# A change to a kernel

A Trainium2 kernel in Tile for eight cores. Each change is traced through the code before it is run; then its result is given, and at the end why.

## The inputs

From the reference program:

~~~python
kernel_name = 'mk_decoder_postln_d1_seqx_r4_b427f4'
~~~

The reference program's inputs, by name, type and shape, before any split over the cores:

~~~text
x: bfloat16 [64, 128, 256]
ctx_1024: bfloat16 [64, 128, 256]
L0_attn_B_w: bfloat16 [64, 256]
L0_attn_C_w: bfloat16 [256, 64]
L0_attn_gate_w: bfloat16 [256, 256]
L0_attn_gate_b: bfloat16 [256]
L0_attn_log_decay: bfloat16 [256]
L0_xattn_w_sim: bfloat16 [768]
L0_xattn_b_sim: bfloat16 [1]
L0_xattn_W_qv: bfloat16 [1024, 256]
L0_xattn_b_qv: bfloat16 [256]
L0_ffn_router_w: bfloat16 [8, 256]
L0_ffn_experts_bias: bfloat16 [8]
L0_ffn_w1: bfloat16 [8, 256, 512]
L0_ffn_w3: bfloat16 [8, 256, 512]
L0_ffn_w2: bfloat16 [8, 512, 256]
L0_ffn_sw1: bfloat16 [1, 256, 512]
L0_ffn_sw3: bfloat16 [1, 256, 512]
L0_ffn_sw2: bfloat16 [1, 512, 256]
~~~

## The kernel

This version passes the check below.

~~~python
import concourse.bass as bass
import concourse.tile as tile
from concourse import mybir
from concourse.masks import make_identity
BF = mybir.dt.bfloat16
F32 = mybir.dt.float32
F32R = mybir.dt.float32r
I32 = mybir.dt.int32
AF = mybir.ActivationFunctionType
ALU = mybir.AluOpType
AX = mybir.AxisListType
ET = mybir.EngineType
NB, L, D, H, E = 8, 128, 256, 512, 8
G = 2
NG = NB // G
NT = 23
CAP = NB * L
DUMMY = 1024
PARTS = [0, 2, 4, 6, 7, 8]
NQ = len(PARTS) - 1
NJ = NQ * 8
EARLY = 2
LAG = 2
RANKS = [list(range(8))]
def input_shard_spec():
    ax = ("core_a", "core_b", "hbm")
    return {"x": (ax, None, None), "ctx_1024": (ax, None, None)}
def kernel(tc, ins, outs):
    nc = tc.nc
    x, ctx, out = ins["x"], ins["ctx_1024"], outs[0]
    from contextlib import ExitStack
    with ExitStack() as es:
        es.enter_context(nc.allow_low_precision("bf16 matmuls"))
        es.enter_context(nc.allow_non_contiguous_dma("small weights"))
        cst = es.enter_context(tc.tile_pool(name="cst", bufs=1))
        fk = es.enter_context(tc.tile_pool(name="fk", bufs=3))
        sm = es.enter_context(tc.tile_pool(name="sm", bufs=4))
        wk_scope = ExitStack()
        wk = wk_scope.enter_context(tc.tile_pool(name="wk", bufs=3))
        pmm = es.enter_context(tc.tile_pool(name="pmm", bufs=5, space=bass.MemoryType.PSUM))
        ptr = es.enter_context(tc.tile_pool(name="ptr", bufs=2, space=bass.MemoryType.PSUM))
        pwm = es.enter_context(tc.tile_pool(name="pwm", bufs=1, space=bass.MemoryType.PSUM))
        warmed = pwm.tile([128, 512], F32, name="warmed")
        def warm(lhsT, rhs):
            nc.tensor.matmul(warmed[:], lhsT, rhs, start=True, stop=True)
        blk = ExitStack()
        blk.enter_context(tc.block(name="tokens", schedule_with_timeline_sim=True))
        nc.scalar.preload_act_table_set("exp_and_others")
        ident = cst.tile([128, 128], BF, name="ident")
        make_identity(nc, ident[:])
        mhalf = cst.tile([128, NB], F32, name="mhalf")
        nc.vector.memset(mhalf[:], -0.5)
        x_tok = cst.tile([128, NB, D], BF, name="x_tok")
        c_tok = cst.tile([128, NB, D], BF, name="c_tok")
        bw = cst.tile([64, D], BF, name="bw")
        cw_ = cst.tile([128, 2, 64], BF, name="cw_")
        vecs = cst.tile([8, 128], BF, name="vecs")
        gw = cst.tile([128, 2, D], BF, name="gw")
        gbr = cst.tile([1, D], BF, name="gbr")
        wqv = cst.tile([128, 8, D], BF, name="wqv")
        bqv = cst.tile([1, D], BF, name="bqv")
        rw = cst.tile([8, D], BF, name="rw")
        eb = cst.tile([1, E], BF, name="eb")
        def load_xc(g, eng):
            s = slice(g * G, (g + 1) * G)
            nc.sync.dma_start(out=x_tok[:, s, :], in_=x[s, :, :].rearrange("b t d -> t b d"))
            eng.dma_start(out=c_tok[:, s, :], in_=ctx[s, :, :].rearrange("b t d -> t b d"))
        nc.scalar.dma_start(out=vecs[6:8, :], in_=ins["L0_attn_log_decay"][:].rearrange("(k p) -> k p", p=128))
        nc.scalar.dma_start(out=vecs[0:6, :], in_=ins["L0_xattn_w_sim"][:].rearrange("(k p) -> k p", p=128))
        load_xc(0, nc.scalar)
        nc.sync.dma_start(out=bw[:], in_=ins["L0_attn_B_w"][:, :])
        nc.sync.dma_start(out=cw_[:], in_=ins["L0_attn_C_w"][:, :].rearrange("(k p) s -> p k s", p=128))
        nc.sync.dma_start(out=gw[:], in_=ins["L0_attn_gate_w"][:, :].rearrange("(k p) d -> p k d", p=128))
        nc.gpsimd.dma_start(out=gbr[:], in_=ins["L0_attn_gate_b"][:].rearrange("(o d) -> o d", o=1))
        nc.gpsimd.dma_start(out=bqv[:], in_=ins["L0_xattn_b_qv"][:].rearrange("(o d) -> o d", o=1))
        nc.gpsimd.dma_start(out=rw[:], in_=ins["L0_ffn_router_w"][:, :])
        nc.gpsimd.dma_start(out=eb[:], in_=ins["L0_ffn_experts_bias"][:].rearrange("(o d) -> o d", o=1))
        load_xc(1, nc.sync)
        nc.sync.dma_start(out=wqv[:], in_=ins["L0_xattn_W_qv"][:, :].rearrange("(k p) d -> p k d", p=128))
        load_xc(2, nc.sync)
        load_xc(3, nc.sync)
        s1 = cst.tile([128, 2, H], BF, name="s1")
        s3 = cst.tile([128, 2, H], BF, name="s3")
        s2 = cst.tile([128, 4, D], BF, name="s2")
        nc.sync.dma_start(out=s1[:], in_=ins["L0_ffn_sw1"][0].rearrange("(k p) h -> p k h", p=128))
        nc.sync.dma_start(out=s3[:], in_=ins["L0_ffn_sw3"][0].rearrange("(k p) h -> p k h", p=128))
        nc.sync.dma_start(out=s2[:], in_=ins["L0_ffn_sw2"][0].rearrange("(k p) h -> p k h", p=128))
        xg = tc.dram_tile([E * CAP + DUMMY, D], BF, name="xg")
        yb = tc.dram_tile([E * CAP + DUMMY, D], BF, name="yb")
        zr = cst.tile([128, 2 * D], BF, name="zr")
        nc.vector.memset(zr[:], 0.0)
        for _ in range(14):
            warm(ident[:], zr[:])
        xgz = xg[:, :].rearrange("(a p r) d -> p a (r d)", p=128, r=2)
        for a in range(0, 36, 18):
            nc.sync.dma_start(out=xgz[:, a:a + 18], in_=zr[:, None, :].to_broadcast([128, 18, 2 * D]))
        w1 = cst.tile([128, E, 2, H], BF, name="w1")
        w3 = cst.tile([128, E, 2, H], BF, name="w3")
        w2 = cst.tile([128, E, 4, D], BF, name="w2")
        for e in range(E):
            nc.sync.dma_start(out=w1[:, e], in_=ins["L0_ffn_w1"][e].rearrange("(k p) h -> p k h", p=128))
            nc.sync.dma_start(out=w3[:, e], in_=ins["L0_ffn_w3"][e].rearrange("(k p) h -> p k h", p=128))
            nc.sync.dma_start(out=w2[:, e], in_=ins["L0_ffn_w2"][e].rearrange("(k p) h -> p k h", p=128))
        identf = cst.tile([128, 128], F32, name="identf")
        nc.vector.tensor_copy(identf[:], ident[:])
        identr = cst.tile([128, 128], F32R, name="identr")
        nc.vector.tensor_copy(identr[:], ident[:])
        ones = cst.tile([128, 128], BF, name="ones")
        nc.vector.memset(ones[:], 1.0)
        pv = ptr.tile([128, 8], BF, tag="t", name="pv")
        nc.tensor.transpose(pv[:], vecs[:], ident[0:8, 0:8])
        vf = cst.tile([128, 8], F32, name="vf")
        nc.vector.tensor_copy(vf[:], pv[:])
        dec = cst.tile([128, 2], F32, name="dec")
        nc.scalar.activation(dec[:], vf[:, 6:8], AF.Tanh, scale=0.5)
        nc.vector.tensor_scalar(dec[:], dec[:], 0.5, 0.5, ALU.mult, ALU.add)
        d0 = cst.tile([128, 2, L], F32, name="d0")
        nc.vector.tensor_copy(d0[:], dec[:, :, None].to_broadcast([128, 2, L]))
        nc.vector.memset(d0[:, :, 0:1], 0.0)
        d1 = cst.tile([128, 2, L], F32, name="d1")
        nc.gpsimd.memset(d1[:], 0.0)
        nc.gpsimd.memset(d1[:, :, 0:1], 1.0)
        W = cst.tile([128, 2, L], F32, name="W")
        nc.vector.tensor_tensor_scan(W[:].rearrange("p a b -> p (a b)"), d0[:].rearrange("p a b -> p (a b)"), d1[:].rearrange("p a b -> p (a b)"), 0.0, ALU.mult, ALU.add)
        pw = pmm.tile([128, 2, 128], F32, tag="mm", name="pw")
        for k in range(2):
            nc.tensor.transpose(pw[:, k], W[:, k], identf[:])
        WT = cst.tile([128, G, D], F32, name="WT")
        for b in range(G):
            nc.vector.tensor_copy(WT[:, b], pw[:].rearrange("p a b -> p (a b)"))
        U = cst.tile([128, 128], BF, name="U")
        nc.gpsimd.memset(U[:], 1.0)
        nc.gpsimd.affine_select(U[:], U[:], [[1, 128]], ALU.is_gt, 0.0, base=0, channel_multiplier=-1)
        Ur = cst.tile([128, 128], F32R, name="Ur")
        nc.vector.tensor_copy(Ur[:], U[:])
        w2b = cst.tile([128, 2, 128], BF, name="w2b")
        nc.vector.tensor_copy(w2b[:], vf[:, 2:4, None].to_broadcast([128, 2, 128]))
        gwT = cst.tile([128, 2, D], F32R, name="gwT")
        for k in range(2):
            pt = ptr.tile([128, 2, 128], BF, tag="t", name="pt")
            for m in range(2):
                nc.tensor.transpose(pt[:, m, :], gw[:, m, k * 128:(k + 1) * 128], ident[:])
            nc.vector.tensor_copy(gwT[:, k, :], pt[:].rearrange("p a b -> p (a b)"))
        cT = cst.tile([64, D], BF, name="cT")
        pt = ptr.tile([64, 2, 128], BF, tag="t", name="pt2")
        for m in range(2):
            nc.tensor.transpose(pt[:, m, :], cw_[:, m, :], ident[:])
        nc.vector.tensor_copy(cT[:], pt[:].rearrange("p a b -> p (a b)"))
        M = cst.tile([128, 2, D], F32R, name="M")
        pm = pmm.tile([128, 2, D], F32, tag="mm", name="pm")
        for k in range(2):
            nc.tensor.matmul(pm[:, k, :], bw[:, k * 128:(k + 1) * 128], cT[:], start=True, stop=True)
        nc.vector.tensor_scalar(M[:], pm[:], 0.5, None, ALU.mult)
        rT = cst.tile([128, 2, E], F32R, name="rT")
        pt = ptr.tile([128, 2, E], BF, tag="t", name="pt3")
        for k in range(2):
            nc.tensor.transpose(pt[:, k, :], rw[:, k * 128:(k + 1) * 128], ident[0:8, 0:8])
        nc.vector.tensor_copy(rT[:], pt[:])
        s2h = cst.tile([128, 4, D], BF, name="s2h")
        nc.gpsimd.tensor_scalar(s2h[:], s2[:], 0.5, None, ALU.mult)
        ii = cst.tile([128, 32], I32, name="ii")
        nc.gpsimd.iota(ii[:], pattern=[[1, 32]], base=0, channel_multiplier=0)
        iof = cst.tile([128, 32], F32, name="iof")
        nc.vector.tensor_copy(iof[:], ii[:])
        io128 = cst.tile([NJ, 32], F32, name="io128")
        nc.vector.tensor_scalar(io128[:], iof[0:NJ, :], 128.0, None, ALU.mult)
        drow = cst.tile([1, 24], F32, name="drow")
        nc.vector.tensor_scalar(drow[:], iof[0:1, 0:24], 128.0, float(E * CAP - 16 * 128), ALU.mult, ALU.add)
        pt = pmm.tile([128, E], F32, tag="mm", name="pt4")
        nc.tensor.matmul(pt[:], ones[0:1, :], eb[:], start=True, stop=True)
        pe_ = pt
        pt = pmm.tile([128, D], F32, tag="mm", name="pt5")
        nc.tensor.matmul(pt[:], ones[0:1, :], bqv[:], start=True, stop=True)
        bqb = cst.tile([128, D], F32, name="bqb")
        nc.vector.tensor_copy(bqb[:], pt[:])
        ebb = cst.tile([128, E], F32, name="ebb")
        nc.vector.tensor_copy(ebb[:], pe_[:])
        ej = cst.tile([NJ, 1], I32, name="ej")
        nc.gpsimd.iota(ej[:], pattern=[[1, 1]], base=0, channel_multiplier=1)
        nc.vector.tensor_scalar(ej[:], ej[:], 7, None, ALU.bitwise_and)
        ejb = cst.tile([NJ, 2], BF, name="ejb")
        nc.vector.tensor_copy(ejb[:, 0:1], ej[:])
        nc.vector.memset(ejb[:, 1:2], 1.0)
        erow = cst.tile([NJ, 1], F32, name="erow")
        nc.vector.tensor_scalar(erow[:], ejb[:, 0:1], float(CAP), None, ALU.mult)
        TS = cst.tile([NJ, NJ], BF, name="TS")
        TE = cst.tile([NJ, NJ], BF, name="TE")
        TP = cst.tile([NJ, NJ], BF, name="TP")
        for t, lo, hi in ((TS, 1, 8), (TE, 0, 7), (TP, 8, 8)):
            nc.gpsimd.memset(t[:], 1.0)
            nc.gpsimd.affine_select(t[:], t[:], [[1, NJ]], ALU.is_ge, 0.0, base=-lo, channel_multiplier=-1)
            nc.gpsimd.affine_select(t[:], t[:], [[-1, NJ]], ALU.is_ge, 0.0, base=hi, channel_multiplier=1)
        nc.vector.tensor_tensor(TP[:], TP[:], TS[:], ALU.subtract)
        x2r = cst.tile([128, NB, D], F32R, name="x2r")
        x2 = cst.tile([128, NB, D], BF, name="x2")
        x2T = cst.tile([128, 2, NB, 128], BF, name="x2T")
        base = cst.tile([128, NB, D], F32, name="base")
        cm = cst.tile([128, NB, E], BF, name="cm")
        addr = cst.tile([128, NB, 2], I32, name="addr")
        cw = cst.tile([128, NB, 2], F32, name="cw")
        scat = []
        def transpose_in(src, evac):
            pt = ptr.tile([128, 2, G, 128], BF, tag="t", name="ptx")
            for k in range(2):
                for b in range(G):
                    nc.tensor.transpose(pt[:, k, b, :], src(b)[:, k * 128:(k + 1) * 128], ident[:])
            evac(pt)
        def layer_norm(pr, dst, n):
            st = sm.tile([128, n, 6], F32, name="st")
            mv = sm.tile([128, n, 2], F32, name="mv")
            for b in range(n):
                nc.vector.bn_stats(st[:, b, :], pr(b))
                nc.vector.bn_aggr(mv[:, b, :], st[:, b, :])
            ve = sm.tile([128, n], F32, name="ve")
            nc.vector.tensor_scalar(ve[:], mv[:, :, 1], 1e-5, None, ALU.add)
            yield
            rs = sm.tile([128, n], F32, name="rs")
            nc.gpsimd.tensor_tensor(rs[:], ve[:], mhalf[:, 0:n], ALU.pow)
            nm = sm.tile([128, n], F32, name="nm")
            nc.vector.scalar_tensor_tensor(nm[:], mv[:, :, 0], -1.0, rs[:], ALU.mult, ALU.mult)
            yield
            for b in range(n):
                nc.scalar.activation(dst(b), pr(b), AF.Identity, bias=nm[:, b:b + 1], scale=rs[:, b:b + 1])
        def stage1(g):
            b0 = g * G
            xT = wk.tile([128, 2, G, L], F32R, name="xT")
            pt = ptr.tile([128, 2, 2, G, 128], BF, tag="t", name="ptx")
            for j, src in enumerate((x_tok, c_tok)):
                for k in range(2):
                    for b in range(G):
                        nc.tensor.transpose(pt[:, j, k, b, :], src[:, b0 + b, k * 128:(k + 1) * 128], ident[:])
            nc.scalar.copy(xT[:], pt[:, 0])
            cTx = wk.tile([128, 2, G, L], BF, name="cTx")
            nc.scalar.copy(cTx[:], pt[:, 1])
            yield
            qT = wk.tile([128, 2, G, L], BF, name="qT")
            for k in range(2):
                nc.gpsimd.tensor_scalar(qT[:, k], cTx[:, k], vf[:, 4 + k:5 + k], vf[:, k:k + 1], ALU.mult, ALU.add)
            pb = pmm.tile([128, G, D], F32, tag="mm", name="pb")
            pg = pmm.tile([128, G, D], F32, tag="mm", name="pg")
            for b in range(G):
                for k in range(2):
                    nc.tensor.matmul(pb[:, b], xT[:, k, b], M[:, k], start=k == 0, stop=k == 1)
            for b in range(G):
                for k in range(2):
                    nc.tensor.matmul(pg[:, b], xT[:, k, b], gwT[:, k], start=k == 0, stop=False)
                nc.tensor.matmul(pg[:, b], ones[0:1, :], gbr[:], start=False, stop=True)
            yield
            warm(ident[:], cTx[:].rearrange("p a b c -> p (a b c)"))
            wb = wk.tile([128, G, D], F32R, name="wb")
            nc.vector.tensor_tensor(wb[:], pb[:], WT[:], ALU.mult)
            th = wk.tile([128, G, D], F32, name="th")
            nc.scalar.activation(th[:], pg[:], AF.Tanh, scale=0.5)
            yield
            ph_ = pmm.tile([128, G, D], F32, tag="mm", name="ph_")
            nc.tensor.matmul(ph_[:].rearrange("p a b -> p (a b)"), Ur[:], wb[:].rearrange("p a b -> p (a b)"), start=True, stop=True)
            yield
            at = th
            nc.vector.scalar_tensor_tensor(at[:], th[:], 1.0, ph_[:], ALU.add, ALU.mult)
            pr = th
            nc.vector.tensor_tensor(pr[:], at[:], x_tok[:, b0:b0 + G], ALU.add)
            x1r = wk.tile([128, G, D], F32R, name="x1r")
            yield from layer_norm(lambda b: pr[:, b, :], lambda b: x1r[:, b, :], G)
            yield
            x1 = wk.tile([128, G, D], BF, name="x1")
            nc.gpsimd.tensor_copy(x1[:], x1r[:])
            x1b = wk.tile([128, G, D], F32R, name="x1b")
            yield
            x1T = wk.tile([128, 2, G, L], BF, name="x1T")
            nc.gpsimd.tensor_tensor(x1b[:], x1r[:], bqb[:, None, :].to_broadcast([128, G, D]), ALU.add)
            px = pmm.tile([128, 2, G, 128], F32, tag="mm", name="px")
            for k in range(2):
                for b in range(G):
                    nc.tensor.matmul(px[:, k, b], x1r[:, b, k * 128:(k + 1) * 128], identr[:], start=True, stop=True)
            nc.scalar.copy(x1T[:], px[:])
            warm(identr[:], wb[:].rearrange("p a b -> p (a b)"))
            yield
            ps = pmm.tile([128, G, L], F32, tag="mm", name="ps")
            for b in range(G):
                for k in range(2):
                    nc.tensor.matmul(ps[:, b], w2b[:, k], cTx[:, k, b], start=k == 0, stop=False)
                for k in range(2):
                    nc.tensor.matmul(ps[:, b], x1T[:, k, b], qT[:, k, b], start=False, stop=k == 1)
            yield
            nmx = sm.tile([128, G], F32, name="nmx")
            nc.vector.reduce_max(nmx[:], ps[:], axis=AX.X, negate=True)
            ex = wk.tile([128, G, L], BF, name="ex")
            sme = sm.tile([128, G], F32, name="sme")
            for b in range(G):
                nc.scalar.activation(ex[:, b], ps[:, b], AF.Exp, bias=nmx[:, b:b + 1], accum_out=sme[:, b:b + 1])
            warm(ident[:], x1T[:].rearrange("p a b c -> p (a b c)"))
            psm = pmm.tile([128, 512], F32, tag="mm", name="psm")
            nc.tensor.transpose(psm[0:G, 0:128], nmx[:], identf[:])
            yield
            rse = sm.tile([128, G], F32, name="rse")
            nc.vector.reciprocal(rse[:], sme[:])
            A = wk.tile([128, G, L], BF, name="A")
            for b in range(G):
                nc.scalar.activation(A[:, b], ex[:, b], AF.Copy, scale=rse[:, b:b + 1])
            mn = sm.tile([G, 1], F32, name="mn")
            nc.vector.tensor_reduce(mn[:], psm[0:G, 0:128], AX.X, ALU.min)
            er = sm.tile([G, 128], BF, name="er")
            nc.scalar.activation(er[:], psm[0:G, 0:128], AF.Exp, bias=mn[:], scale=-1.0)
            yield
            pa = ptr.tile([128, 3, 128], BF, tag="t", name="pa")
            for b in range(G):
                nc.tensor.transpose(pa[:, b], A[:, b], ident[:])
            nc.tensor.transpose(pa[:, 2, 0:G], er[:], ident[0:G, 0:G])
            AT = wk.tile([128, G * L + G], BF, name="AT")
            nc.scalar.copy(AT[:], pa[:].rearrange("p a b -> p (a b)")[:, 0:G * L + G])
            bt = AT[:, G * L:]
            yield
            ph = pmm.tile([128, 2, G, L], F32, tag="mm", name="ph")
            for b in range(G):
                for m in range(2):
                    nc.tensor.matmul(ph[:, m, b], c_tok[:, b0 + b, m * 128:(m + 1) * 128], AT[:, b * L:(b + 1) * L], start=True, stop=True)
            pc = psm[:, 128:128 + 3 * G].rearrange("p (a b) -> p a b", b=G)
            nc.tensor.matmul(pc[:, 2, :], ones[:], bt, start=True, stop=True)
            for b in range(G):
                for m in range(2):
                    nc.tensor.matmul(pc[:, m, b:b + 1], x1[:, b, m * 128:(m + 1) * 128], bt[:, b:b + 1], start=True, stop=True)
            yield
            hqT = wk.tile([128, 2, G, L], BF, name="hqT")
            nc.scalar.copy(hqT[:], ph[:])
            rb = sm.tile([128, G], F32, name="rb")
            nc.vector.reciprocal(rb[:], pc[:, 2, :])
            hc = sm.tile([128, 2, G], F32, name="hc")
            nc.vector.tensor_tensor(hc[:], pc[:, 0:2, :], rb[:, None, :].to_broadcast([128, 2, G]), ALU.mult)
            xhc = wk.tile([128, 2, G, L], BF, name="xhc")
            for m in range(2):
                for b in range(G):
                    nc.scalar.activation(xhc[:, m, b], x1T[:, m, b], AF.Copy, scale=hc[:, m, b:b + 1])
            xhq = wk.tile([128, 2, G, L], BF, name="xhq")
            nc.vector.tensor_tensor(xhq[:], x1T[:], hqT[:], ALU.mult)
            yield
            warm(ident[:], hqT[:].rearrange("p a b c -> p (a b c)"))
            pz = pmm.tile([128, G, D], F32, tag="mm", name="pz")
            for b in range(G):
                nc.tensor.matmul(pz[:, b], identr[:], x1b[:, b], start=True, stop=False)
                for i, f in ((0, x1T), (3, xhc), (1, hqT), (2, xhq)):
                    for k in range(2):
                        nc.tensor.matmul(pz[:, b], f[:, k, b], wqv[:, 2 * i + k], start=False, stop=(i == 2 and k == 1))
            bs = slice(b0, b0 + G)
            yield
            yield from layer_norm(lambda b: pz[:, b, :], lambda b: x2r[:, b0 + b, :], G)
            yield
            nc.gpsimd.tensor_copy(x2[:, bs], x2r[:, bs])
            p2 = pmm.tile([128, 2, G, 128], F32, tag="mm", name="p2")
            for k in range(2):
                for b in range(G):
                    nc.tensor.matmul(p2[:, k, b], x2r[:, b0 + b, k * 128:(k + 1) * 128], identr[:], start=True, stop=True)
            x2Tr = wk.tile([128, 2, G, 128], F32R, name="x2Tr")
            nc.scalar.copy(x2Tr[:], p2[:])
            yield
            nc.gpsimd.tensor_copy(x2T[:, :, bs, :], x2Tr[:])
            warm(identr[:], x2Tr[:].rearrange("p a b c -> p (a b c)"))
            pl = pmm.tile([128, G, E], F32, tag="mm", name="pl")
            for b in range(G):
                for k in range(2):
                    nc.tensor.matmul(pl[:, b], x2Tr[:, k, b], rT[:, k], start=k == 0, stop=k == 1)
            yield
            lg = sm.tile([128, G, E], F32, name="lg")
            nc.vector.tensor_tensor(lg[:], pl[:], ebb[:, None, :].to_broadcast([128, G, E]), ALU.add)
            t8 = sm.tile([128, G, 8], F32, name="t8")
            i8 = sm.tile([128, G, 8], mybir.dt.uint32, name="i8")
            for b in range(G):
                nc.vector.max(t8[:, b], lg[:, b])
                nc.vector.max_index(i8[:, b], t8[:, b], lg[:, b])
            i8f = sm.tile([128, G, 2], F32, name="i8f")
            nc.vector.tensor_copy(i8f[:], i8[:, :, 0:2])
            oh = sm.tile([128, G, 2, E], F32, name="oh")
            nc.vector.tensor_tensor(oh[:], iof[:, None, None, 0:E].to_broadcast([128, G, 2, E]), i8f[:, :, :, None].to_broadcast([128, G, 2, E]), ALU.is_equal)
            mk = sm.tile([128, G, E], BF, name="mk")
            nc.vector.tensor_tensor(mk[:], oh[:, :, 0], oh[:, :, 1], ALU.add)
            for b in range(G):
                if b0 + b == 0:
                    nc.gpsimd.tensor_copy(cm[:, 0], mk[:, 0])
                else:
                    nc.gpsimd.tensor_tensor(cm[:, b0 + b], cm[:, b0 + b - 1], mk[:, b], ALU.add)
            yield
            pp = pmm.tile([128, G, E], F32, tag="mm", name="pp")
            for b in range(G):
                nc.tensor.matmul(pp[:, b], U[:], mk[:, b], start=True, stop=b0 + b == 0)
                if b0 + b > 0:
                    nc.tensor.matmul(pp[:, b], ones[:], cm[:, b0 + b - 1], start=False, stop=True)
            yield
            at_ = sm.tile([128, G, 2, E], F32, name="at_")
            nc.vector.tensor_tensor(at_[:], oh[:], pp[:, :, None, :].to_broadcast([128, G, 2, E]), ALU.mult)
            ad = sm.tile([128, G, 2], F32, name="ad")
            nc.vector.reduce_sum(ad[:], at_[:], axis=AX.X)
            nc.vector.scalar_tensor_tensor(addr[:, bs], i8f[:], float(CAP), ad[:], ALU.mult, ALU.add)
            df = sm.tile([128, G], F32, name="df")
            nc.vector.tensor_tensor(df[:], t8[:, :, 0], t8[:, :, 1], ALU.subtract)
            tw = sm.tile([128, G], F32, name="tw")
            nc.scalar.activation(tw[:], df[:], AF.Tanh, scale=0.5)
            nc.gpsimd.tensor_scalar(cw[:, bs, 0], tw[:], 0.5, 0.5, ALU.mult, ALU.add)
            nc.gpsimd.tensor_scalar(cw[:, bs, 1], tw[:], -0.5, 0.5, ALU.mult, ALU.add)
            for b in range(G):
                for k in range(2):
                    i = nc.gpsimd.indirect_dma_start(
                        out=xg[:, :], out_offset=bass.IndirectOffsetOnAxis(ap=addr[:, b0 + b, k:k + 1], axis=0),
                        in_=x2[:, b0 + b, :], in_offset=None)
                    for j in scat:
                        tc.declare_no_dep(i.ins, j.ins, reason="scatters of distinct (token, expert) slots write distinct rows")
                    scat.append(i)
        def shared(b, silu):
            p1 = pmm.tile([128, 4, 128], F32, tag="mm", name="p1")
            p3 = pmm.tile([128, 4, 128], F32, tag="mm", name="p3")
            for p, w in ((p1, s1), (p3, s3)):
                for h in range(4):
                    for k in range(2):
                        nc.tensor.matmul(p[:, h], w[:, k, h * 128:(h + 1) * 128], x2T[:, k, b], start=k == 0, stop=k == 1)
            yield
            hh = fk.tile([128, 4, 128], BF, name="hh")
            if silu:
                sg = fk.tile([128, 4, 128], BF, name="sg")
                nc.scalar.activation(sg[:], p1[:], AF.Silu)
                yield
                nc.vector.tensor_tensor(hh[:], sg[:], p3[:], ALU.mult)
            else:
                tg = fk.tile([128, 4, 128], F32, name="tg", bufs=2)
                nc.scalar.activation(tg[:], p1[:], AF.Tanh, scale=0.5)
                yield
                nc.vector.scalar_tensor_tensor(tg[:], tg[:], 1.0, p1[:], ALU.add, ALU.mult)
                nc.vector.tensor_tensor(hh[:], tg[:], p3[:], ALU.mult)
            yield
            py = pmm.tile([128, D], F32, tag="mm", name="py")
            for h in range(4):
                nc.tensor.matmul(py[:], hh[:, h], (s2 if silu else s2h)[:, h], start=h == 0, stop=False)
            nc.tensor.matmul(py[:], identr[:], x2r[:, b], start=False, stop=True)
            yield
            nc.scalar.copy(base[:, b], py[:])
        def tile_list():
            pn = pmm.tile([NJ, 4], F32, tag="mm", name="pn")
            cmq = sm.tile([128, NQ, E], BF, name="cmq")
            for q in range(NQ):
                nc.vector.tensor_copy(cmq[:, q], cm[:, PARTS[q + 1] - 1])
            nc.tensor.matmul(pn[:, 0:1], cmq[:].rearrange("p q e -> p (q e)"), ones[:, 0:1], start=True, stop=True)
            ni = sm.tile([NJ, 1], I32, name="ni")
            nc.vector.tensor_scalar(ni[:], pn[:, 0:1], 127.0, None, ALU.add)
            nc.vector.tensor_scalar(ni[:], ni[:], 7, None, ALU.arith_shift_right)
            nt = sm.tile([NJ, 1], BF, name="nt")
            nc.vector.tensor_copy(nt[:], ni[:])
            po = pmm.tile([NJ, 4], F32, tag="mm", name="po")
            for i, t in enumerate((TS, TE, TP)):
                nc.tensor.matmul(po[:, i:i + 1], t[:], nt[:], start=True, stop=True)
            se = sm.tile([NJ, 3], F32, name="se")
            nc.vector.tensor_copy(se[:], po[:, 0:3])
            at2 = sm.tile([NJ, 1], F32, name="at2")
            nc.vector.scalar_tensor_tensor(at2[:], se[:, 2:3], 128.0, erow[:], ALU.mult, ALU.add)
            ge = sm.tile([NJ, 24], F32, name="ge")
            nc.vector.tensor_scalar(ge[:], iof[0:NJ, 0:24], se[:, 0:1], None, ALU.is_ge)
            inT = sm.tile([NJ, 24], BF, name="inT")
            nc.vector.scalar_tensor_tensor(inT[:], iof[0:NJ, 0:24], se[:, 1:2], ge[:], ALU.is_lt, ALU.mult)
            rm = sm.tile([NJ, 24], BF, name="rm")
            nc.vector.scalar_tensor_tensor(rm[:], io128[:, 0:24], at2[:], inT[:], ALU.add, ALU.mult)
            pt_ = pmm.tile([1, 3, 24], F32, tag="mm", name="pt_")
            nc.tensor.matmul(pt_[:, 2], ejb[:, 1:2], inT[:], start=True, stop=True)
            nc.tensor.matmul(pt_[:, 0], ejb[:, 0:1], inT[:], start=True, stop=True)
            nc.tensor.matmul(pt_[:, 1], ejb[:, 1:2], rm[:], start=True, stop=True)
            tab = cst.tile([1, 2, 24], I32, name="tab")
            vd = sm.tile([1, 24], F32, name="vd")
            nc.vector.tensor_scalar(vd[:], pt_[:, 2], -1.0, 1.0, ALU.mult, ALU.add)
            nc.vector.tensor_tensor(vd[:], vd[:], drow[:], ALU.mult)
            nc.vector.tensor_copy(tab[:, 0], pt_[:, 0])
            nc.vector.tensor_tensor(tab[:, 1], vd[:], pt_[:, 1], ALU.add)
            return tab
        def chain(g):
            yield from stage1(g)
            if g < EARLY:
                for b in range(G):
                    yield from shared(g * G + b, False)
        def interleave(run):
            tick = 0
            while run:
                for item in list(run):
                    if item[0] <= tick and next(item[1], run) is run:
                        run.remove(item)
                tick += 1
        interleave([(LAG * g, chain(g)) for g in range(NG)])
        tab = tile_list()
        interleave([(2 * i, shared(b, True)) for i, b in enumerate(range(EARLY * G, NB))])
        blk.close()
        wk_scope.close()
        eregs, rregs = [], []
        why = "values computed by tile_list always lie in range"
        for i0 in range(0, 24, 4):
            n = min(4, NT - i0)
            _, v = nc.values_load_multi_w_load_instructions(tab[0:1, 0, i0:i0 + n], engines=[ET.PE], min_val=0, max_val=E - 1, skip_runtime_bounds_check_because=why)
            eregs += v
            _, v = nc.values_load_multi_w_load_instructions(tab[0:1, 1, i0:i0 + n], engines=[ET.SP], min_val=0, max_val=E * CAP + DUMMY - 128, skip_runtime_bounds_check_because=why)
            rregs += v
        INFO = mybir.DependencyInfo(mybir.DependencyClass.Sync, mybir.DependencyReason.DATA)
        stores, gathers = [], []
        def load_tile(i):
            xt = fk.tile([128, D], BF, name="xt", bufs=5)
            ld = nc.sync.dma_start(out=xt[:], in_=xg[bass.ds(rregs[i], 128), :])
            for s in scat:
                tc.add_manual_dep(ld.ins, s.ins.name, INFO, reason="gathered rows")
            return xt
        ek = es.enter_context(tc.tile_pool(name="ek", bufs=1))
        def xpose(i, xt):
            pt = ptr.tile([128, 2, 128], BF, tag="t", name="ptg")
            for k in range(2):
                nc.tensor.transpose(pt[:, k], xt[:, k * 128:(k + 1) * 128], ident[:])
            xgT = fk.tile([128, 2, 128], BF, name="xgT")
            nc.scalar.copy(xgT[:], pt[:])
            return xgT
        def up(i, xgT):
            p1 = pmm.tile([128, H], F32, tag="mm", name="e1")
            p3 = pmm.tile([128, H], F32, tag="mm", name="e3")
            for p, w in ((p1, w1), (p3, w3)):
                for k in range(2):
                    nc.tensor.matmul(p[:], xgT[:, k], w[:, bass.ds(eregs[i], 1), k, :].rearrange("p o h -> p (o h)"), start=k == 0, stop=k == 1)
            sg = fk.tile([128, H], BF, name="esg")
            nc.scalar.activation(sg[:], p1[:], AF.Silu)
            hh = fk.tile([128, H], BF, name="ehh")
            nc.vector.tensor_tensor(hh[:], sg[:], p3[:], ALU.mult)
            return hh
        def hpose(i, hh):
            pt = ptr.tile([128, 4, 128], BF, tag="t", name="pth")
            for h in range(4):
                nc.tensor.transpose(pt[:, h], hh[:, h * 128:(h + 1) * 128], ident[:])
            hT = fk.tile([128, 4, 128], BF, name="ehT")
            nc.vector.tensor_copy(hT[:], pt[:])
            return hT
        def down(i, hT):
            py = pmm.tile([128, D], F32, tag="mm", name="ey")
            for h in range(4):
                nc.tensor.matmul(py[:], hT[:, h], w2[:, bass.ds(eregs[i], 1), h, :].rearrange("p o d -> p (o d)"), start=h == 0, stop=h == 3)
            ys = fk.tile([128, D], BF, name="ys", bufs=6)
            nc.scalar.copy(ys[:], py[:])
            st = nc.sync.dma_start(out=yb[bass.ds(rregs[i], 128), :], in_=ys[:])
            for j in stores + gathers:
                tc.declare_no_dep(st.ins, j.ins, reason="each tile of the list has rows of its own, read only by gathers of sequences whose slots it holds")
            stores.append(st)
        fin = ek.tile([128, NB, D], BF, name="fin")
        allr = [ek.tile([128, 8, PARTS[q + 1] - PARTS[q], D], BF, name=f"allr{q}") for q in range(NQ)]
        yg = ek.tile([128, NB, 2, D], BF, name="yg")
        acc = base
        def gather(b):
            for k in range(2):
                ga = nc.gpsimd.indirect_dma_start(
                    out=yg[:, b, k, :], out_offset=None, in_=yb[:, :],
                    in_offset=bass.IndirectOffsetOnAxis(ap=addr[:, b, k:k + 1], axis=0))
                for st in stores:
                    tc.add_manual_dep(ga.ins, st.ins.name, INFO, reason="rows of the tiles done so far")
                gathers.append(ga)
        def combine(q, i, st):
            b = PARTS[q] + i
            nc.vector.scalar_tensor_tensor(acc[:, b], yg[:, b, 0], cw[:, b, 0:1], base[:, b], ALU.mult, ALU.add)
            nc.vector.scalar_tensor_tensor(acc[:, b], yg[:, b, 1], cw[:, b, 1:2], acc[:, b], ALU.mult, ALU.add)
            nc.vector.bn_stats(st[:, i, :], acc[:, b])
        def norm(q, st):
            n = PARTS[q + 1] - PARTS[q]
            mv = sm.tile([128, n, 2], F32, name=f"mvo{n}")
            for i in range(n):
                nc.vector.bn_aggr(mv[:, i, :], st[:, i, :])
            ve = sm.tile([128, n], F32, name=f"veo{n}")
            nc.vector.tensor_scalar(ve[:], mv[:, :, 1], 1e-5, None, ALU.add)
            rs = sm.tile([128, n], F32, name=f"rso{n}")
            nc.gpsimd.tensor_tensor(rs[:], ve[:], mhalf[:, 0:n], ALU.pow)
            return mv, rs
        def apply(q, mv, rs):
            n = PARTS[q + 1] - PARTS[q]
            nm = sm.tile([128, n], F32, name=f"nmo{n}")
            nc.vector.scalar_tensor_tensor(nm[:], mv[:, :, 0], -1.0, rs[:], ALU.mult, ALU.mult)
            for i in range(n):
                b = PARTS[q] + i
                if i == 1:
                    nc.vector.tensor_scalar(fin[:, b], acc[:, b], rs[:, i:i + 1], nm[:, i:i + 1], ALU.mult, ALU.add)
                else:
                    nc.scalar.activation(fin[:, b], acc[:, b], AF.Identity, bias=nm[:, i:i + 1], scale=rs[:, i:i + 1])
        def send(q, cc):
            inc = cc.remote_dma_broadcast_einops(allr[q][:], fin[:, PARTS[q]:PARTS[q + 1]], remote_sem=cc.sems[q], repeat="R p b f -> S p R b f")
            cc.wait_inc(cc.sems[q], inc, acquire=[allr[q][:]])
        def store(q):
            for i, b in enumerate(range(PARTS[q], PARTS[q + 1])):
                nc.sync.dma_start(out=out[:, :, :].rearrange("(r b) t d -> b t r d", r=8)[b], in_=allr[q][:, :, i])
        DONE = [min(NT, PARTS[q + 1] * L * 2 // 128 + E - 1) for q in range(NQ)]
        events = {}
        for q in range(NQ):
            n = PARTS[q + 1] - PARTS[q]
            for i in range(n):
                events.setdefault(DONE[q] + 2 + i, []).append(("gather", q, i))
                events.setdefault(DONE[q] + 4 + i, []).append(("tally", q, i))
            events.setdefault(DONE[q] + 3 + n, []).append(("zscale", q, 0))
            events.setdefault(DONE[q] + 4 + n, []).append(("send", q, 0))
            events.setdefault(DONE[q] + 6 + n, []).append(("store", q, 0))
        with tc.collective(replica_groups=RANKS, shared_outs=[a[:] for a in allr], sems=NQ) as cc:
            xts = {i: load_tile(i) for i in range(4)}
            xT_ = {i: xpose(i, xts[i]) for i in range(2)}
            hs, hT_, stats = {0: up(0, xT_[0])}, {}, {}
            with tc.manual_schedule(engines={ET.PE, ET.Activation, ET.DVE, ET.Pool}):
                for i in range(max(events) + 1):
                    if i + 4 < NT:
                        xts[i + 4] = load_tile(i + 4)
                    if i + 1 < NT:
                        hs[i + 1] = up(i + 1, xT_[i + 1])
                    if i < NT:
                        hT_[i] = hpose(i, hs[i])
                    if i + 2 < NT:
                        xT_[i + 2] = xpose(i + 2, xts[i + 2])
                    if 0 < i <= NT:
                        down(i - 1, hT_[i - 1])
                    for what, q, j in sorted(events.get(i, ())):
                        if what == "gather":
                            gather(PARTS[q] + j)
                        elif what == "tally":
                            if j == 0:
                                stats[q] = sm.tile([128, 3, 6], F32, name="sto")
                            combine(q, j, stats[q])
                        elif what == "zscale":
                            stats[q] = norm(q, stats[q])
                        elif what == "send":
                            apply(q, *stats[q])
                            send(q, cc)
                        else:
                            store(q)
~~~

## The check

Each version is built for the chip and then run in the instruction-level simulator with its race detector on. The run must end, and the outputs must be finite and agree with the reference within bounds. A version can fail by a data race, a semaphore race, a deadlock, NaN or inf, wrong values, a read of memory that it has not written, or a refusal by the build. The simulator fills memory that was never written with NaN and refuses most reads of bytes that still belong to an earlier tile. Tile gives a tile its slot at its first write; tiles of one tag take their slots in the order in which the code first writes them, while other ready work may be reordered; a deadlock over slots is found when the kernel is built.

## Change 1, to the kernel above

~~~diff
--- before.py
+++ after.py
@@ -20,7 +20,7 @@
 NQ = len(PARTS) - 1
 NJ = NQ * 8
 EARLY = 2
-LAG = 2
+LAG = 1
 RANKS = [list(range(8))]
 def input_shard_spec():
     ax = ("core_a", "core_b", "hbm")
@@ -307,7 +307,7 @@
                 nc.tensor.transpose(pa[:, b], A[:, b], ident[:])
             nc.tensor.transpose(pa[:, 2, 0:G], er[:], ident[0:G, 0:G])
             AT = wk.tile([128, G * L + G], BF, name="AT")
-            nc.scalar.copy(AT[:], pa[:].rearrange("p a b -> p (a b)")[:, 0:G * L + G])
+            nc.vector.tensor_copy(AT[:], pa[:].rearrange("p a b -> p (a b)")[:, 0:G * L + G])
             bt = AT[:, G * L:]
             yield
             ph = pmm.tile([128, 2, G, L], F32, tag="mm", name="ph")
@@ -329,7 +329,7 @@
             xhc = wk.tile([128, 2, G, L], BF, name="xhc")
             for m in range(2):
                 for b in range(G):
-                    nc.scalar.activation(xhc[:, m, b], x1T[:, m, b], AF.Copy, scale=hc[:, m, b:b + 1])
+                    nc.vector.tensor_scalar(xhc[:, m, b], x1T[:, m, b], hc[:, m, b:b + 1], None, ALU.mult)
             xhq = wk.tile([128, 2, G, L], BF, name="xhq")
             nc.vector.tensor_tensor(xhq[:], x1T[:], hqT[:], ALU.mult)
             yield
@@ -352,7 +352,7 @@
             x2Tr = wk.tile([128, 2, G, 128], F32R, name="x2Tr")
             nc.scalar.copy(x2Tr[:], p2[:])
             yield
-            nc.gpsimd.tensor_copy(x2T[:, :, bs, :], x2Tr[:])
+            nc.vector.tensor_copy(x2T[:, :, bs, :], x2Tr[:])
             warm(identr[:], x2Tr[:].rearrange("p a b c -> p (a b c)"))
             pl = pmm.tile([128, G, E], F32, tag="mm", name="pl")
             for b in range(G):
@@ -374,9 +374,9 @@
             nc.vector.tensor_tensor(mk[:], oh[:, :, 0], oh[:, :, 1], ALU.add)
             for b in range(G):
                 if b0 + b == 0:
-                    nc.gpsimd.tensor_copy(cm[:, 0], mk[:, 0])
+                    nc.vector.tensor_copy(cm[:, 0], mk[:, 0])
                 else:
-                    nc.gpsimd.tensor_tensor(cm[:, b0 + b], cm[:, b0 + b - 1], mk[:, b], ALU.add)
+                    nc.vector.tensor_tensor(cm[:, b0 + b], cm[:, b0 + b - 1], mk[:, b], ALU.add)
             yield
             pp = pmm.tile([128, G, E], F32, tag="mm", name="pp")
             for b in range(G):
~~~

### Trace

1. The diff, in order.
   - `LAG = 2` becomes `LAG = 1`: `interleave` starts chain g at tick g instead of 2g.
   - The `AT` copy moves from Scalar to Vector and reads PSUM tile `pa`.
   - `xhc` becomes a Vector `tensor_scalar` with pointer scalar `hc`.
   - The `x2T` copy moves from Pool to Vector.
   - The `cm` copy and add move from Pool to Vector.

2. Vector legality of the moved work. `AT` has one PSUM input (bf16) and an SBUF output; the PSUM page of the Trainium skill lets VectorE read PSUM at any dtype, so it stands. `xhc` has one SBUF tensor and a `[128,1]` F32 scalar. `x2T` casts F32R to BF. `cm` adds two BF tensors, both starting at partition 0. Producers and names are unchanged, and Tile derives the waits from the tile accesses. These four hunks are legal.

3. Segments of `stage1`, split at its yields, counting the two inside each `layer_norm`:
   - 0: `ptx`, `xT`, `cTx`. 1: `qT`, `pb`, `pg`. 2: `wb`, `th`. 3: `ph_`. 4 to 6: layer norm into `x1r`. 7: `x1`.
   - 8: `x1b`, `px`, `x1T`. 9: `ps`. 10: `nmx`, `ex`, `psm`. 11: `A`, `er`. 12: `pa`, `AT`. 13: `ph`, `pc`.
   - 14: `hqT`, `hc`, `xhc`, `xhq`. 15: `pz`. 16 to 18: layer norm into `x2r`. 19: `p2`. 20: `pl`. 22: `pp`.

4. With lag 1, chain g runs segment t-g at tick t, lower g first. The first writes in "mm" run:
   - t1 pb0 pg0; t2 pb1 pg1; t3 ph_0 pb2 pg2; t4 ph_1 pb3 pg3; t5 ph_2; t6 ph_3.
   - t8 px0; t9 ps0 px1; t10 psm0 ps1 px2; t11 psm1 ps2 px3; t12 psm2 ps3; t13 ph0 psm3; t14 ph1; t15 pz0 ph2; t16 pz1 ph3.

5. Do the early ticks run out of slots? pb and pg fall free when `wb` and `th` are written. The fourth `wb` waits for `warm(identr[:], wb...)` of chain 0, in segment 8 after px0. In "mm" order, ph_3 precedes px0, and ph_3's first write `nc.tensor.matmul(ph_[:]..., Ur[:], wb[:]...)` needs wb3. The second argument of that warm is wb0 itself, so wb0 could be held until the warm, but the warm writes only `warmed` and reads `identr` and wb0; it does not read px0. It can run once wb0 exists, since ready work may be reordered. The fourth `th` waits for the x1r0 activations, which need ph_0, already earlier. No cycle here.

6. `x1T` has three slots from `wk = ... bufs=3`. Chain 3's x1T is the fourth and needs x1T0's slot. The last readers of x1T0 are `xhc`, `xhq` and, in segment 15, `for i, f in ((0, x1T), (3, xhc), (1, hqT), (2, xhq))` writing pz0. So x1T3 can be written only after those pz0 matmuls.

7. What must come before pz0? In step 4's order, psm3 (t13) is first written ahead of pz0 (t15). Its first write is `nc.tensor.transpose(psm[0:G, 0:128], nmx[:], identf[:])`. nmx3 is `reduce_max` over ps3, and ps3 is finished by `nc.tensor.matmul(ps[:, b], x1T[:, k, b], qT[:, k, b], ...)`, which reads x1T3.

8. The chain closes: psm3 needs nmx3, then ps3, then x1T3, then the release of x1T0, then pz0, and pz0 stands behind psm3 in tag "mm". Could reordering break it? Only across tags; within "mm" the first writes keep code order. Free slots do not help either, since the order alone holds pz0 back.

9. The same arithmetic at lag 2: psm3 lands at tick 6+10 = 16 and pz0 at tick 15, so pz0 precedes psm3. ps3 is also at tick 15 but after chain 0's turn, and px3 at 14 needs only x1r3. The old order therefore had no such cycle.

10. The same wait also binds x1b3, which needs x1b0 read by pz0, but x1b3 is not on the path to psm3. The code of the later stages (`shared`, the tile list, the experts) is untouched.

11. The four engine moves look legal. The lag change forms a cycle over x1T slots and "mm" order that holds on every schedule, so a slot deadlock when the kernel is built is expected, before any simulation.

Verdict before the run: it deadlocks (chance of passing: 4 in 100).

### Result

The version deadlocked.

~~~text
concourse.bass_interp.DeadlockException: Deadlock detected!
Tile cTx_420 (needed by I-421, InstTensorCopy from kernel.py::234) is waiting for a slot of tag 'cTx' (without tag= or offset=, a tile's tag is its name) of pool 'wk' (bufs=3); all of that tag's slots are held by cTx_324, cTx_352, cTx_385.
Tile wb_473 (needed by I-474, InstTensorTensor from kernel.py::251) is waiting for a slot of tag 'wb' (without tag= or offset=, a tile's tag is its name) of pool 'wk' (bufs=3); all of that tag's slots are held by wb_355, wb_390, wb_436.
If the tiles on a line above must be live at the same time, raise bufs= for their tag or give some of them another tag.
Core 0, ins I-441, InstTensorScalarPtr from kernel.py::238 deadlocked waiting for instruction I-421, InstTensorCopy from kernel.py::234 to complete in instruction I-441
Core 0, ins I-442, InstTensorScalarPtr from kernel.py::238 deadlocked waiting for instruction I-421, InstTensorCopy from kernel.py::234 to complete in instruction I-442
Core 0, ins I-472, InstMatmult from kernel.py::45 deadlocked waiting for instruction I-421, InstTensorCopy from kernel.py::234 to complete in instruction I-472
Core 0, ins I-495, InstMatmult from kernel.py::256 deadlocked waiting for instruction I-474, InstTensorTensor from kernel.py::251 to complete in instruction I-495
Core 0, ins I-505, InstTensorScalarPtr from kernel.py::259 deadlocked waiting for instruction I-495, InstMatmult from kernel.py::256 to complete in instruction I-505
Core 0, ins I-506, InstTensorTensor from kernel.py::261 deadlocked waiting for instruction I-505, InstTensorScalarPtr from kernel.py::259 to complete in instruction I-506
Core 0, ins I-510, InstBNStats from kernel.py::212 deadlocked waiting for instruction I-506, InstTensorTensor from kernel.py::261 to complete in instruction I-510
Core 0, ins I-511, InstBNStatsAggregate from kernel.py::213 deadlocked waiting for instruction I-510, InstBNStats from kernel.py::212 to complete in instruction I-511
[cut]
~~~

## Trying a fix

`LAG = 1` set it off. cTx_420, the fourth cTx, waits for cTx_324, read until ps0. Tag "mm" puts ps0 behind px0 and px0 behind ph_3 (likely I-495), which waits for wb_473. That tile needs wb_355 back from `warm(identr[:], wb...)` at tick 8. All warms write `warmed`, so this one follows chain 3's warm on cTx (I-472, tick 5), which waits for cTx_420's copy, I-421: a cycle. Step 5 missed the order over `warmed`. Steps 6 to 8 hold a second cycle, over x1T. The message is cut. Both need a fourth slot, 1024 bytes a partition each. SBUF is nearly full, so raising all of `wk` would not fit; xT, 2048 bytes a slot and read only through segment 1, can give one up.

~~~diff
--- before.py
+++ after.py
@@ -224,5 +224,5 @@
         def stage1(g):
             b0 = g * G
-            xT = wk.tile([128, 2, G, L], F32R, name="xT")
+            xT = wk.tile([128, 2, G, L], F32R, name="xT", bufs=2)
             pt = ptr.tile([128, 2, 2, G, 128], BF, tag="t", name="ptx")
             for j, src in enumerate((x_tok, c_tok)):
@@ -231,5 +231,5 @@
                         nc.tensor.transpose(pt[:, j, k, b, :], src[:, b0 + b, k * 128:(k + 1) * 128], ident[:])
             nc.scalar.copy(xT[:], pt[:, 0])
-            cTx = wk.tile([128, 2, G, L], BF, name="cTx")
+            cTx = wk.tile([128, 2, G, L], BF, name="cTx", bufs=4)
             nc.scalar.copy(cTx[:], pt[:, 1])
             yield
@@ -267,5 +267,5 @@
             x1b = wk.tile([128, G, D], F32R, name="x1b")
             yield
-            x1T = wk.tile([128, 2, G, L], BF, name="x1T")
+            x1T = wk.tile([128, 2, G, L], BF, name="x1T", bufs=4)
             nc.gpsimd.tensor_tensor(x1b[:], x1r[:], bqb[:, None, :].to_broadcast([128, G, D]), ALU.add)
             px = pmm.tile([128, 2, G, 128], F32, tag="mm", name="px")
~~~

No chain waits for a cTx or x1T slot, so both cycles open, and the `wk` total is unchanged. xT2 at tick 2 follows the last reads of xT0 at tick 1. wb3, th3, qT3, x1_3 and x1b3 still wait for chain 0, but no release they need depends on them. The "mm" order peaks at pp2 on tick 24, where the release of pl3 by `lg` frees a slot. An overlooked order remains the risk. Chance of passing: 84 in 100.

The patched version passed the check.

The run confirms that the three `bufs=` edits together pass the check, though not on a chip. They cure the fault with `LAG = 1` and the engine moves kept, and give up one `xT` slot, so chain 2's `xT` waits for chain 0's. The x1T edit was not tested alone. "Both need a fourth slot" is too strong: a fourth `wb` slot would also open the first cycle, at 2048 bytes.

## Why change 1 failed

The order on `warmed` comes from the code's single tile; the "mm" order is Tile's rule for tiles of one tag. Slot waits are safe when each release precedes the new first write in code order. A later release is safe too when it needs nothing that waits for the new write: at `LAG = 2` the fourth `cTx` (tick 6) still waits for `ps` of chain 0 (tick 9). At `LAG = 2` chain 0's wb warm (tick 8) runs before chain 3's cTx warm (tick 8, later turn), and `ps` of chain 0 (tick 9) before `ph_` of chain 3 (tick 9, later turn).

On a chip. The build stops while the instructions are being ordered, so no program exists and nothing reaches a chip.

The trace in hindsight. The forecast was right, but by another cycle than the reported one. Step 5 met the wb wait and dismissed it, and two of its sentences are false: "It can run once wb0 exists" and "No cycle here". It counted the warm's inputs and left out the order over `warmed`, and it never tested the cTx slots.

Steps 6 to 8 recount correctly: psm3 at tick 13, pz0 at 15, three `x1T` slots. The printed message does not name that second cycle, and no run tested it by itself; in the patched version the fourth `x1T` slot removes its wait. Step 11 names only this cycle, but the cTx and wb cycle comes earlier in the order. Step 2's engine moves stand in the patched version, which passed.

To carry over. When a stagger between interleaved chains shrinks, list the last reader of every few-slot tag, and count writes to a shared scratch tile such as `warmed` as an order among those readers, alongside the first-write order of each tag.
